# A change to a kernel

A Trainium2 kernel in Tile for eight cores. Each change is traced through the code before it is run; then its result is given, and at the end why.

## The reference

~~~python
import numpy as np
import jax
import jax.numpy as jnp
def _softmax(x, axis=-1):
    return jax.nn.softmax(x, axis=axis)
def _gelu(x):
    return jax.nn.gelu(x, approximate=True)
def _silu(x):
    return jax.nn.silu(x)
def _sigmoid(x):
    return jax.nn.sigmoid(x)
def _layernorm(x, axis=-1, eps=1e-05):
    m = jnp.mean(x, axis=axis, keepdims=True)
    v = jnp.var(x, axis=axis, keepdims=True)
    return (x - m) / jnp.sqrt(v + eps)
def _scatter_add(tgt, idx, src, axis=0):
    return tgt.at[idx].add(src)
def _segment_sum(src, seg, n):
    return jax.ops.segment_sum(src, seg, n)
kernel_name = 'mk_adaln_d1_jaxref_r8_395dfc'
def setup_float32(seed: int=0):
    np.random.seed(seed)
    _w = jnp.asarray
    def _L0_attn_setup():
        import jax, jax.numpy as jnp
        import numpy as np
        HEADS = 16
        KV_HEADS = 4
        DIM_HEAD = 64
        SCALE = DIM_HEAD ** (-0.5)
        def _rotate_half(x):
            x1, x2 = jnp.split(x, 2, axis=-1)
            return jnp.concatenate((-x2, x1), axis=-1)
        def _rope_freqs(n, d):
            inv_freq = 1.0 / 10000.0 ** (jnp.arange(0, d, 2, dtype=jnp.float32) / d)
            freqs = jnp.einsum('i,j->ij', jnp.arange(n, dtype=jnp.float32), inv_freq)
            return jnp.concatenate((freqs, freqs), axis=-1)
        key = jax.random.key(0)
        ks = jax.random.split(key, 4)
        b, n, dim = (2, 256, 128)
        inner = HEADS * DIM_HEAD
        s = dim ** (-0.5)
        return {'x': jax.random.normal(ks[0], (b, n, dim), jnp.float32), 'Wq': jax.random.normal(ks[1], (dim, inner), jnp.float32) * s, 'Wkv': jax.random.normal(ks[2], (dim, DIM_HEAD * KV_HEADS * 2), jnp.float32) * s, 'Wo': jax.random.normal(ks[3], (inner, dim), jnp.float32) * s, 'bo': jnp.zeros((dim,), jnp.float32)}
    _L0_attn_in = _L0_attn_setup()
    def _L0_ffn_setup():
        import jax, jax.numpy as jnp
        import numpy as np
        def _binarize(w):
            alpha = jax.lax.stop_gradient(jnp.mean(jnp.abs(w), axis=1, keepdims=True))
            bw = alpha * jnp.sign(w)
            return w + jax.lax.stop_gradient(bw - w)
        key = jax.random.key(0)
        k1, k2, k3, k4, k5 = jax.random.split(key, 5)
        D, H = (128, 512)
        x = jax.random.normal(k1, (64, 196, D), dtype=jnp.float32)
        w1 = jax.random.normal(k2, (H, D), dtype=jnp.float32) * 0.02
        b1 = jax.random.normal(k3, (H,), dtype=jnp.float32) * 0.02
        w2 = jax.random.normal(k4, (D, H), dtype=jnp.float32) * 0.02
        b2 = jax.random.normal(k5, (D,), dtype=jnp.float32) * 0.02
        return {'x': x, 'w1': w1, 'b1': b1, 'w2': w2, 'b2': b2}
    _L0_ffn_in = _L0_ffn_setup()
    _L0_c = _w((lambda *s: np.random.randn(*s).astype(np.float32) * 0.05)(16, 128))
    _L0_wmod = _w((lambda *s: np.random.randn(*s).astype(np.float32) * 0.05)(128, 6 * 128) * 128 ** (-0.5))
    _d = {'L0_attn_x': _L0_attn_in['x'], 'L0_attn_Wq': _L0_attn_in['Wq'], 'L0_attn_Wkv': _L0_attn_in['Wkv'], 'L0_attn_Wo': _L0_attn_in['Wo'], 'L0_attn_bo': _L0_attn_in['bo'], 'L0_ffn_w1': _L0_ffn_in['w1'], 'L0_ffn_b1': _L0_ffn_in['b1'], 'L0_ffn_w2': _L0_ffn_in['w2'], 'L0_ffn_b2': _L0_ffn_in['b2'], 'L0_c': _L0_c, 'L0_wmod': _L0_wmod}
    _x0 = _d['L0_attn_x']
    _d['L0_attn_x'] = jax.random.normal(jax.random.fold_in(jax.random.key(0), 1), (16, 256, 128), dtype=_x0.dtype)
    del _x0
    return _d
def reference_float32(L0_attn_x, L0_attn_Wq, L0_attn_Wkv, L0_attn_Wo, L0_attn_bo, L0_ffn_w1, L0_ffn_b1, L0_ffn_w2, L0_ffn_b2, L0_c, L0_wmod):
    def _L0_attn_ref(x, Wq, Wkv, Wo, bo):
        import jax, jax.numpy as jnp
        import numpy as np
        HEADS = 16
        KV_HEADS = 4
        DIM_HEAD = 64
        SCALE = DIM_HEAD ** (-0.5)
        def _rotate_half(x):
            x1, x2 = jnp.split(x, 2, axis=-1)
            return jnp.concatenate((-x2, x1), axis=-1)
        def _rope_freqs(n, d):
            inv_freq = 1.0 / 10000.0 ** (jnp.arange(0, d, 2, dtype=jnp.float32) / d)
            freqs = jnp.einsum('i,j->ij', jnp.arange(n, dtype=jnp.float32), inv_freq)
            return jnp.concatenate((freqs, freqs), axis=-1)
        b, n, dim = x.shape
        g = HEADS // KV_HEADS
        q = (x @ Wq).reshape(b, n, HEADS, DIM_HEAD).transpose(0, 2, 1, 3)
        kv = (x @ Wkv).reshape(b, n, 2 * KV_HEADS, DIM_HEAD)
        k = kv[:, :, :KV_HEADS].transpose(0, 2, 1, 3)
        v = kv[:, :, KV_HEADS:].transpose(0, 2, 1, 3)
        freqs = _rope_freqs(n, DIM_HEAD)
        cos, sin = (jnp.cos(freqs), jnp.sin(freqs))
        q = q * cos + _rotate_half(q) * sin
        k = k * cos + _rotate_half(k) * sin
        k = jnp.repeat(k, g, axis=1)
        v = jnp.repeat(v, g, axis=1)
        dots = jnp.einsum('bhid,bhjd->bhij', q, k) * SCALE
        attn = jax.nn.softmax(dots, axis=-1)
        out = jnp.einsum('bhij,bhjd->bhid', attn, v)
        out = out.transpose(0, 2, 1, 3).reshape(b, n, HEADS * DIM_HEAD)
        return out @ Wo + bo
    def _L0_ffn_ref(x, w1, b1, w2, b2):
        import jax, jax.numpy as jnp
        import numpy as np
        def _binarize(w):
            alpha = jax.lax.stop_gradient(jnp.mean(jnp.abs(w), axis=1, keepdims=True))
            bw = alpha * jnp.sign(w)
            return w + jax.lax.stop_gradient(bw - w)
        bw1 = _binarize(w1)
        h = jnp.einsum('bsd,hd->bsh', x, bw1) + b1
        h = jax.nn.gelu(h, approximate=False)
        bw2 = _binarize(w2)
        out = jnp.einsum('bsh,dh->bsd', h, bw2) + b2
        return out
    x = L0_attn_x
    mod = (_silu(L0_c) @ L0_wmod).reshape(L0_c.shape[0], 6, 1, -1)
    sa, ca, ga, sb, cb, gb = (mod[:, 0], mod[:, 1], mod[:, 2], mod[:, 3], mod[:, 4], mod[:, 5])
    ga = (2 * (ga >= 0) - 1) * jnp.maximum(jnp.abs(ga), 0.25)
    gb = (2 * (gb >= 0) - 1) * jnp.maximum(jnp.abs(gb), 0.25)
    h = _layernorm(x, axis=-1) * (1 + ca) + sa
    x = x + ga * _L0_attn_ref(h, L0_attn_Wq, L0_attn_Wkv, L0_attn_Wo, L0_attn_bo)
    h = _layernorm(x, axis=-1) * (1 + cb) + sb
    x = x + gb * _L0_ffn_ref(h, L0_ffn_w1, L0_ffn_b1, L0_ffn_w2, L0_ffn_b2)
    return x
_drawn_inputs = setup_float32
def setup_float32(seed=0):
    import zlib
    import numpy as np
    out = dict(_drawn_inputs(seed))
    spreads = {'L0_attn_bo': (0.0, 0.325)}
    factors = {'L0_ffn_w1': 6.708, 'L0_ffn_b1': 8.0, 'L0_ffn_w2': 6.502, 'L0_ffn_b2': 8.0}
    for name, (base, spread) in spreads.items():
        noise = np.random.default_rng([zlib.crc32(name.encode()), seed]).standard_normal(out[name].shape)
        drawn = base * np.exp(spread * noise) if base else spread * noise
        out[name] = jnp.asarray(drawn.astype(out[name].dtype))
    for name, factor in factors.items():
        out[name] = (out[name] * factor).astype(out[name].dtype)
    return out
def setup_inputs():
    return {k: jnp.asarray(v).astype(jnp.bfloat16) for k, v in setup_float32(0).items()}
def reference(**inputs):
    out = reference_float32(**{k: v.astype(jnp.float32) for k, v in inputs.items()})
    return jax.tree.map(lambda v: v.astype(jnp.bfloat16), out)
~~~

## The kernel

This version passes the check below. Lines that stand in the diff are not repeated here, as marked.

~~~python
import numpy as np
import ml_dtypes
import concourse.bass as bass
import concourse.tile as tile
from concourse import mybir
from concourse.libnrt import (
    PhysicalAddress,
    get_dma_mask_from_physical,
    logical_to_physical_core_id,
)
AF = mybir.ActivationFunctionType
OP = mybir.AluOpType
BF = mybir.dt.bfloat16
F32 = mybir.dt.float32
AX = mybir.AxisListType
EPS = 1e-5
# ... lines 17 to 27 stand in the diff
    return {"L0_attn_x": (mesh, None, None), "L0_c": (mesh, None)}
def _consts():
    ident = np.eye(128, dtype=np.float32)
    fold = np.zeros((128, 128), np.float32)
    for m in range(128):
        d = m if m < 64 else (m - 64 + 32) % 64
        fold[d, m] = 1.0
        fold[64 + (d + 32) % 64, m] = 1.0
    freq = 1.0 / 10000.0 ** (np.arange(0, 64, 2, dtype=np.float32) / 64)
    pos = np.array([2 * p + c for c in range(2) for p in range(128)], np.float32)
    ang = np.concatenate([freq, freq])[:, None] * pos[None, :]
    sign = np.where(np.arange(64) < 32, 1.0, -1.0)[:, None]
    table = np.concatenate([np.cos(ang), sign * np.sin(ang)], 0)
    return np.concatenate([ident, fold, table], 1).astype(ml_dtypes.bfloat16)
def kernel(tc, ins, outs):
    nc = tc.nc
    x, cin = ins["L0_attn_x"], ins["L0_c"]
    wq, wkv, wo = ins["L0_attn_Wq"], ins["L0_attn_Wkv"], ins["L0_attn_Wo"]
    w1, w2 = ins["L0_ffn_w1"], ins["L0_ffn_w2"]
    out = outs[0]
    cdram = nc.inline_tensor(_consts(), name="adaln_consts")
# ... lines 49 to 58 stand in the diff
        xb = [T([128, 2, 128], BF, f"x{b}") for b in range(2)]
        con = T([128, 512], BF, "con")
        cT = T([128, 2], BF, "cT")
        wmods = T([128, 768], BF, "wmods")
        wqs = [T([128, 4, 2, 64], BF, f"wqs{g}") for g in range(4)]
        wks = T([128, 4, 2, 64], BF, "wks")
        wvs = T([128, 256], BF, "wvs")
        wos = T([128, 8, 128], BF, "wos")
        w1s = T([128, 4, 128], BF, "w1s")
        w2s = T([128, 512], BF, "w2s")
        vec = T([128, 2], BF, "vec")
        b1c = T([128, 4], BF, "b1c")
        ones = T([128, 256], BF, "ones")
        epst = T([128, 1], F32, "epst")
        mhalf = T([128, 2], F32, "mhalf")
        ident, fold, rope = con[:, 0:128], con[:, 128:256], con[:, 256:512]
        def load_wq(eng, g, d):
            eng.dma_start(out=wqs[g][:, :, d, :], in_=wq[:, g * 256:(g + 1) * 256].rearrange("k (h e) -> k h e", h=4))
        def load_wk(eng, d):
            eng.dma_start(out=wks[:, :, d, :], in_=wkv[:, 0:256].rearrange("k (h e) -> k h e", h=4))
        nc.scalar.preload_act_table_set("natural_log_exp_and_others")
        nc.sync.dma_start(out=xb[0][:], in_=x[0].rearrange("(p c) d -> p c d", c=2))
        nc.scalar.dma_start(out=cT[:], in_=cin.rearrange("b d -> d b"), allow_slow_non_contiguous=True)
        nc.sync.dma_start(out=wmods[:], in_=ins["L0_wmod"][:, :])
        nc.scalar.dma_start(out=con[:], in_=cdram[:, :])
        load_wk(nc.sync, 0)
        load_wk(nc.scalar, 1)
        load_wq(nc.sync, 0, 0)
        load_wq(nc.sync, 0, 1)
        nc.gpsimd.dma_start(out=wvs[:], in_=wkv[:, 256:512])
        nc.gpsimd.dma_start(out=xb[1][:], in_=x[1].rearrange("(p c) d -> p c d", c=2))
        nc.gpsimd.dma_start(out=w1s[:], in_=w1.rearrange("(p c) d -> p c d", c=4))
        nc.gpsimd.dma_start(out=w2s[:], in_=w2[:, :])
        for g in (1, 2, 3):
            for d in range(2):
                load_wq(nc.sync, g, d)
        nc.sync.dma_start(out=wos[:], in_=wo.rearrange("(c p) d -> p c d", p=128))
        nc.sync.dma_start(out=vec[:, 0:1], in_=ins["L0_attn_bo"].rearrange("(p o) -> p o", o=1), allow_slow_non_contiguous=True)
        nc.sync.dma_start(out=vec[:, 1:2], in_=ins["L0_ffn_b2"].rearrange("(p o) -> p o", o=1), allow_slow_non_contiguous=True)
        nc.sync.dma_start(out=b1c[:], in_=ins["L0_ffn_b1"].rearrange("(p c) -> p c", c=4))
        ex = T([128, 2], F32, "ex")
        sc = T([128, 2], BF, "sc")
        mod = T([128, 6, 2], F32, "mod")
        ca1 = T([128, 2], F32, "ca1")
        cb1 = T([128, 2], F32, "cb1")
        xn = [T([128, 2, 128], BF, f"xn{b}") for b in range(2)]
        hT = [T([128, 256], BF, f"hT{b}") for b in range(2)]
        gcl = T([128, 2, 2], F32, "gcl")
        gt = T([128, 2, 2], F32, "gt")
        bgt = T([128, 2, 2], F32, "bgt")
        dg = T([128, 2, 3, 128], BF, "dg")
        gabc = T([128, 2, 128], BF, "gabc")
        wog = [T([128, 8, 128], BF, f"wog{b}") for b in range(2)]
        al = T([128, 5], F32, "al")
        ag = T([128, 2], F32, "ag")
        junk = T([128, 512], BF, "junk")
        sg1 = T([128, 4, 128], BF, "sg1")
        sg2 = T([128, 512], BF, "sg2")
        w1T = T([128, 512], BF, "w1T")
        w2T = [T([128, 4, 128], BF, f"w2T{b}") for b in range(2)]
        lg = [T([128, 2], F32, f"lg{b}") for b in range(2)]
# ... lines 120 to 126 stand in the diff
        qs = T([128, 8, 2, 4, 128], BF, "qs")
        ob = T([128, 8, 2, 256], BF, "ob")
        oT = T([128, 8, 2, 2, 128], BF, "oT")
        rcs = T([128, 8, 2, 4], F32, "rcs")
        mv = [T([128, 2, 2], F32, f"mv{b}") for b in range(2)]
        st = [T([128, 2, 6], F32, f"st{b}") for b in range(2)]
        rs = [T([128, 2], F32, f"rs{b}") for b in range(2)]
        mvt = [T([128, 2], F32, f"mvt{j}") for j in range(4)]
        stt = [T([128, 6], F32, f"stt{j}") for j in range(4)]
        rst = [T([128, 1], F32, f"rst{j}") for j in range(4)]
        vet = [T([128, 1], F32, f"vet{j}") for j in range(4)]
        x1 = [T([128, 128], F32, f"x1{j}") for j in range(4)]
        h2 = [T([128, 128], BF, f"h2{j}") for j in range(4)]
        h2T = [T([128, 128], BF, f"h2T{j}") for j in range(4)]
# ... lines 141 to 149 stand in the diff
            else:
                nc.vector.tensor_copy(out=out, in_=in_)
        def op_stat(e, b):
            for c in range(2):
                nc.vector.bn_stats(out=st[b][:, c, :], in_=xb[b][:, c, :])
            for c in range(2):
                nc.vector.bn_aggr(out=mv[b][:, c, :], in_=st[b][:, c, :])
        def op_rs(e, b):
            nc.scalar.activation(out=lg[b][:], in_=mv[b][:, :, 1], func=AF.Ln, bias=epst[:, 0:1])
            nc.scalar.activation(out=rs[b][:], in_=lg[b][:], func=AF.Exp, scale=-0.5)
        def op_xn(e, b):
            eng = nc.gpsimd if e == "G" else nc.vector
# ... lines 162 to 168 stand in the diff
            nc.vector.tensor_scalar(out=hT[b][:], in0=ps.pop(("tx", b))[:], scalar1=ca1[:, b:b + 1], scalar2=mod[:, 0, b:b + 1], op0=OP.mult, op1=OP.add)
        def op_mex(e):
            nc.scalar.activation(out=ex[:], in_=cT[:], func=AF.Exp, scale=-1.0)
        def op_msl(e):
            nc.vector.tensor_scalar_add(out=ex[:], in0=ex[:], scalar1=1.0)
# ... lines 174 to 180 stand in the diff
            mps = ps.pop("mm")
# ... lines 182 to 200 stand in the diff
            copy(e, va[:, 4 * b:4 * b + 4, :, 0:64], ps.pop(("vp", b))[:].rearrange("p k (g d) -> p g k d", g=4))
        def rope4(qc):
# ... lines 203 to 209 stand in the diff
            nc.vector.tensor_mul(out=qs[:, bg, qc], in0=ps.pop(("q", bg, qc))[:], in1=rope4(qc))
        def op_ra(e, bg, qc):
            qa = ps["qa", bg, qc] = wrk.tile([128, 4, 128], BF, name="qa", tag="qa", bufs=4)
# ... lines 213 to 231 stand in the diff
            nc.vector.tensor_mul(
                out=ob[:, bg, qc].rearrange("p (h d) -> p h d", h=4),
                in0=ps.pop(("p", bg, qc))[:, :, 0:64], in1=rcs[:, bg, qc].unsqueeze(2).to_broadcast([128, 4, 64]))
        def op_na(e, bg, qc):
            oa = ps["oa", bg, qc] = wrk.tile([128, 4, 64], BF, name="oa", tag="oa", bufs=4)
            nc.scalar.copy(out=oa[:], in_=ps["p", bg, qc][:, :, 0:64])
        def op_ng(e, bg, qc):
            nc.gpsimd.tensor_mul(
# ... lines 240 to 250 stand in the diff
        def op_oc(e, bg, n, qc):
# ... lines 252 to 266 stand in the diff
            nc.vector.tensor_scalar_add(out=vet[ch][:], in0=mvt[ch][:, 1:2], scalar1=EPS)
        def op_xc(e, ch):
            copy(e, x1[ch][:], ps["w", ch][:])
        def op_pw(e, ch):
            nc.gpsimd.tensor_tensor(out=rst[ch][:], in0=vet[ch][:], in1=mhalf[:, 0:1], op=OP.pow)
        def op_h2(e, ch):
# ... lines 273 to 288 stand in the diff
                nc.tensor.matmul(out=ps["hp", ch][:, k, :], lhsT=w1T[:, k * 128:(k + 1) * 128], rhs=h2T[ch][:], start=False, stop=k == 3)
# ... lines 290 to 297 stand in the diff
                nc.tensor.matmul(out=ps["f", ch][:], lhsT=hg[ch][:, k, :], rhs=w2T[ch // 2][:, k, :], start=False, stop=k == 3)
        def op_fin(e, ch):
            nc.vector.tensor_add(out=fin[:, ch * 128:(ch + 1) * 128], in0=ps.pop(("f", ch))[:], in1=x1[ch][:])
        def op_ck(e):
            r = rcs[:].rearrange("p s q h -> p (s q h)")
# ... lines 303 to 313 stand in the diff
            for i, j in ((0, 2), (1, 5)):
                nc.gpsimd.tensor_scalar(out=gt[:, i, :], in0=mod[:, j, :], scalar1=0.0, scalar2=2.0, op0=OP.is_ge, op1=OP.mult)
            nc.gpsimd.tensor_scalar_add(out=gt[:], in0=gt[:], scalar1=-1.0)
            for i, j in ((0, 2), (1, 5)):
                nc.gpsimd.tensor_mul(out=gcl[:, i, :], in0=gt[:, i, :], in1=mod[:, j, :])
            nc.gpsimd.tensor_scalar_max(out=gcl[:], in0=gcl[:], scalar1=0.25)
            nc.gpsimd.tensor_mul(out=gcl[:], in0=gcl[:], in1=gt[:])
        def diag(j, b, col):
            nc.gpsimd.tensor_scalar(out=dg[:, b, j, :], in0=ident, scalar1=col, scalar2=0.0, op0=OP.mult, op1=OP.add)
        def op_dga(e):
# ... lines 324 to 330 stand in the diff
        def op_wog(e, b):
            nc.gpsimd.tensor_mul(out=wog[b][:], in0=wos[:], in1=gabc[:, b, :].unsqueeze(1).to_broadcast([128, 8, 128]))
        def op_bgd(e):
            for i in range(2):
                nc.gpsimd.tensor_scalar(out=bgt[:, i, :], in0=gcl[:, i, :], scalar1=vec[:, i:i + 1], scalar2=None, op0=OP.mult)
            for b in range(2):
                diag(1, b, bgt[:, 0, b:b + 1])
                diag(2, b, bgt[:, 1, b:b + 1])
        def op_ab1(e):
            if e == "A":
                for c in range(4):
                    nc.scalar.activation(out=junk[:, c * 128:(c + 1) * 128], in_=w1s[:, c, :], func=AF.Abs, accum_out=al[:, c:c + 1])
            else:
                nc.vector.tensor_reduce(out=al[:, 0:4], in_=w1s[:], axis=AX.X, op=OP.add, apply_absolute_value=True)
        def op_ab2(e):
            if e == "A":
                nc.scalar.activation(out=junk[:], in_=w2s[:], func=AF.Abs, accum_out=al[:, 4:5])
            else:
                nc.vector.tensor_reduce(out=al[:, 4:5], in_=w2s[:], axis=AX.X, op=OP.add, apply_absolute_value=True)
        def op_sg1(e):
            nc.scalar.sign(out=sg1[:], in_=w1s[:])
        def op_sg2(e):
            nc.scalar.sign(out=sg2[:], in_=w2s[:])
        def op_al(e):
            for c in range(4):
                nc.gpsimd.tensor_scalar(out=sg1[:, c, :], in0=sg1[:, c, :], scalar1=al[:, c:c + 1], scalar2=1.0 / 128, op0=OP.mult, op1=OP.mult)
        def op_ag(e):
            nc.gpsimd.tensor_scalar(out=ag[:], in0=gcl[:, 1, :], scalar1=al[:, 4:5], scalar2=1.0 / 512, op0=OP.mult, op1=OP.mult)
# ... lines 359 to 371 stand in the diff
            copy(e, w2T[b][:].rearrange("p c d -> p (c d)"), ps.pop(("tw2", b))[:])
        table = {}
        for b in range(2):
            for n, f in (("stat", op_stat), ("rs", op_rs), ("xn", op_xn), ("tx", op_tx), ("ht", op_ht), ("vp", op_vp), ("vc", op_vc),
# ... lines 376 to 382 stand in the diff
                         ("hb", op_hb), ("hp", op_hp), ("gl", op_gl), ("fb", op_fb), ("f", op_f), ("fin", op_fin)):
                table[f"{n}{ch}"] = (f, ch)
        for bg in range(8):
            for qc in range(2):
# ... lines 387 to 395 stand in the diff
        for k in range(8):
            table[f"fl{k}"] = (op_fl,)
        for n, f in (("mex", op_mex), ("msl", op_msl), ("mm", op_mm), ("mcp", op_mcp), ("tbl", op_tbl), ("ck", op_ck), ("bp", op_bp), ("bs", op_bs),
# ... lines 399 to 405 stand in the diff
            nc.vector.memset(ones[:], 1.0)
            nc.vector.memset(epst[:], EPS)
# ... lines 408 to 425 stand in the diff
                    nc.vector.tensor_reduce(out=mx[:], in_=sx[:], axis=AX.X, op=OP.max)
                    nc.vector.tensor_scalar_mul(out=mx[:], in0=mx[:], scalar1=-0.125)
# ... lines 428 to 440 stand in the diff
                    rx = wrk.tile([128, 2], F32, name="rx", tag="rx")
                    nc.vector.reciprocal(out=rx[:], in_=ox[:, :, 64])
# ... lines 443 to 458 stand in the diff
                op_xc("V", ch)
                op_pw("G", ch)
# ... lines 461 to 476 stand in the diff
                r = arm.logical % 8
                base = arm.logical - r
                src = int(arm) % 128
                dst = logical_to_physical_core_id(base, arm.node_id_4)
                if r == 0:
                    tot = 0
                    for q in range(1, 8):
                        s = logical_to_physical_core_id(base + q, arm.node_id_4)
                        tot += bin(get_dma_mask_from_physical(s, dst)).count("1")
                    cc.wait_entry_barrier(synchronizes=[land[:, 1:8, :]])
                    pairs = out.rearrange("(r b) (p c) d -> b p r (c d)", b=2, c=2)
                    nc.sync.dma_start(out=pairs[0][:, 0, :], in_=land[:, 0, 0:256])
                    cc.wait_inc(recv[0], tot, acquire=[land[:, 1:8, 0:256]])
                    nc.sync.dma_start(out=pairs[0][:, 1:8, :], in_=land[:, 1:8, 0:256])
                    cc.wait_inc(recv[1], 2 * tot, acquire=[land[:, 1:8, 256:512]])
                    nc.sync.dma_start(out=pairs[1], in_=land[:, :, 256:512])
                else:
                    pa = PhysicalAddress.from_phys(dst, node_id=arm.node_id_4)
                    mask = get_dma_mask_from_physical(src, dst)
                    for lo, hi, sem in ((0, 256, recv[0]), (256, 384, recv[1]), (384, 512, recv[1])):
                        cc.remote_dma(land[:, r, lo:hi], fin[:, lo:hi], remote_sem=sem, pid=pa.pnc, routing_id=pa.rid, dma_engine_mask=mask)
~~~

## The check

Each version is built for the chip and then run in the instruction-level simulator with its race detector on. The run must end, and the outputs must be finite and agree with the reference within bounds. A version can fail by a data race, a semaphore race, a deadlock, NaN or inf, wrong values, a read of memory that it has not written, or a refusal by the build. The simulator fills memory that was never written with NaN and refuses most reads of bytes that still belong to an earlier tile. Tile gives a tile its slot at its first write; tiles of one tag take their slots in the order in which the code first writes them, while other ready work may be reordered; a deadlock over slots is found when the kernel is built. The race detector takes semaphore waits and drains, with what follows from them, as order. Queue order serves between TensorE's matmuls and transposes, except in the row-tile case below; on another engine it does not order a compute instruction's write after an earlier compute instruction's read, whatever the distance. It also counts as data races, when nothing orders them, two engines on one PSUM bank and 32-partition quadrant, reads included; two matmuls from different row tiles of one tiling mode into one bank and quadrant; and two Pool instructions in which different Q7 cores both read or both write the same 16 partitions, the cores being counted from each operand's start partition. A wait on an engine's compute instruction covers its earlier compute instructions. Most reads of SBUF or PSUM bytes last written under another tensor's name are refused, padding included.

## Change 1, to the kernel above

~~~diff
--- before.py
+++ after.py
@@ -17,11 +17,35 @@
 LO, HI = 1e-20, 1e20
 ET = mybir.EngineType
 ORDER = """
-stat0:V mex:A msl:V mm:P fl0:P rs0:A xn0:V mcp:V gate:G dga:G cb1:G tx0:P fl2:P fl3:P ht0:V q0.1:P ra0.1:A stat1:V rs1:A sg2:A q0.0:P r0.0:V fl1:P u0_0:P ur0_0:V u0_1:P ur0_1:V u0_23:P ur0_23:V gap:P gabc:A q1.1:P ra1.1:A q1.0:P r1.0:V q2.1:P r2.1:V sg1:A kp0_23:P xn1:G tx1:P ht1:V q2.0:P r2.0:V kc0_23:A s2.1.1:P e2.1.1:A q3.1:P r3.1:V rg0.1:G q3.0:P ra3.0:A rg3.0:G ab1:V al:G q4.0:P ra4.0:A rg4.0:G s2.1.0:P e2.1.0:A u1_23:P ur1_23:V u1_01:P ur1_01:V s3.1.0:P e3.1.0:A q7.0:P r7.0:V s3.1.1:P e3.1.1:A kp1_23:P kc1_23:V s3.0.1:P e3.0.1:A ab2:V ag:G vp0:P vc0:A s3.0.0:P e3.0.0:A q6.0:P r6.0:V s2.0.1:P e2.0.1:A vp1:P vc1:V p3.1:P rc3.1:V rg1.1:G kp0_0:P kc0_0:A s2.0.0:P e2.0.0:A p3.0:P rc3.0:V nm3.0:V s7.0.0:P e7.0.0:A kp0_1:P kc0_1:V q5.0:P r5.0:V s0.1.1:P e0.1.1:A q5.1:P r5.1:V s0.0.1:P e0.0.1:A p2.0:P rc2.0:V nm2.0:V s0.0.0:P e0.0.0:A w2a0:G tw20:P cw20:V s0.1.0:P e0.1.0:A kp1_01:P kc1_01:V s1.0.0:P e1.0.0:A wog0:G q7.1:P r7.1:V s1.0.1:P e1.0.1:A na3.1:A ng3.1:G p0.0:P rc0.0:V nm0.0:V s1.1.1:P e1.1.1:A s4.0.1:P e4.0.1:A q6.1:P r6.1:V q4.1:P r4.1:V s1.1.0:P e1.1.0:A tw1:P s5.0.0:P e5.0.0:A p1.0:P rc1.0:V na1.0:A w2a1:G s5.0.1:P e5.0.1:A cw1:V p1.1:P rc1.1:V na1.1:A s4.0.0:P e4.0.0:A tw21:P cw21:V p2.1:P rc2.1:V nm2.1:V s6.0.1:P e6.0.1:A p5.0:P rc5.0:V na5.0:A t2.0+:P oc2.0+:V wog1:G s6.0.0:P e6.0.0:A p4.0:P s7.0.1:P e7.0.1:A ng1.1:G rc4.0:V nm4.0:V t2.1+:P oc2.1+:V s7.1.0:P e7.1.0:A p6.0:P rc6.0:V nm6.0:V s5.1.0:P e5.1.0:A ng5.0:G t4.0+:P oc4.0+:V s4.1.0:P e4.1.0:A p0.1:P s5.1.1:P e5.1.1:A ng1.0:G t0.0+:P oc0.0+:V p7.0:P rc7.0:V nm7.0:V s4.1.1:P e4.1.1:A bgd:G wb0:P wo2.0+:P t1.1:P oc1.1:A s6.1.0:P e6.1.0:A rc0.1:V nm0.1:V p5.1:P rc5.1:V na5.1:A ng5.1:G s6.1.1:P e6.1.1:A t0.1:P oc0.1:V p4.1:P rc4.1:V nm4.1:V s7.1.1:P e7.1.1:A tbl:A t6.0+:P oc6.0+:V wo0.0+:P st2_0:V pw0:G xc0:A p6.1:P rc6.1:V nm6.1:V wb2:P wo6.0+:P wo4.0+:P p7.1:P rc7.1:V na7.1:A ng7.1:G t4.1+:P oc4.1+:A st2_2:V pw2:G xc2:A wb1:P wo1.1:P wo2.1+:P wo0.1:P hb2:P h2_0:V t2_0:P fb0:P st2_1:V xc1:A pw1:G hh0:V wb3:P wo4.1+:P t6.1+:P h2_1:G ck:V hb0:P hp0:P h2_2:V oc6.1+:V bp:P bs:V t2_2:P wo6.1+:P hh2:V t2_1:P hp2:P st2_3:V pw3:G hh1:V gl0:A f0:P fin0:V hb1:P xc3:A h2_3:V hp1:P fb2:P fb1:P gl2:A f2:P fin2:V hb3:P t2_3:P hh3:V gl1:A f1:P LOAD fin1:V fb3:P IF hp3:P gl3:A f3:P fin3:V
+stat0:V mex:A msl:V mm:P@0 fl0:P@0 fl1:P@1 rs0:A xn0:V tx0:P@1 fl2:P@0 mcp:V gate:G ht0:V dga:G stat1:V rs1:A
+fl3:P@1 u0_0:P@0 ur0_0:V u0_1:P@1 ur0_1:V q0.0:P@0 ra0.0:A rg0.0:G vp0:P@1 xn1:V tx1:P@0 vc0:A ab2:A ab1:V
+gap:P@1 gabc:A q1.1:P@0 sg2:A ht1:V u1_23:P@1 r1.1:V ur1_23:V kd1_23:D q2.0:P@0 r2.0:V sg1:A q1.0:P@1 r1.0:V
+ag:G kd0_0:D ka0_0:G s0.0.1:P@0 u1_01:P@0 ur1_01:V e0.0.1:A s0.0.0:P@1 e0.0.0:A q0.1:P@1 r0.1:V w2a0:G
+tw20:P@0 cw20:A q2.1:P@0 r2.1:V kd0_1:D ka0_1:G s1.0.1:P@0 e1.0.1:A s1.0.0:P@1 e1.0.0:A wog0:G u0_23:P@1
+ur0_23:V p0.0:P@0 q3.1:P@0 r3.1:V s1.1.0:P@0 e1.1.0:A s1.1.1:P@1 e1.1.1:A q4.0:P@1 ra4.0:A rc0.0:V nm0.0:V
+p1.0:P@1 rc1.0:V kp0_23:P@0 kc0_23:V ka1_23:G s0.1.0:P@0 e0.1.0:A p1.1:P@0 rc1.1:V nm1.1:V s0.1.1:P@1 e0.1.1:A
+q4.1:P@1 r4.1:V q7.0:P@0 r7.0:V na1.0:A s3.1.0:P@0 e3.1.0:A al:G tw1:P@1 cw1:V s2.1.1:P@1 e2.1.1:A q5.1:P@1
+ra5.1:A p0.1:P@0 rc0.1:V nm0.1:V s3.1.1:P@0 e3.1.1:A q6.1:P@0 r6.1:V s2.1.0:P@1 e2.1.0:A ng1.0:G t0.0+:P@0
+oc0.0+:V q5.0:P@1 r5.0:V s2.0.1:P@0 q6.0:P@0 r6.0:V e2.0.1:A s6.1.0:P@1 e6.1.0:A p2.1:P@1 rc2.1:V rg4.0:G
+s2.0.0:P@0 e2.0.0:A rg5.1:G q7.1:P@1 ra7.1:A p3.1:P@0 rc3.1:V nm3.1:V q3.0:P@0 r3.0:V kd1_01:D ka1_01:G
+s5.1.0:P@1 e5.1.0:A s4.1.0:P@0 e4.1.0:A vp1:P@1 vc1:A t0.1+:P@1 s3.0.0:P@1 e3.0.0:A nm2.1:V t2.1+:P@0
+s3.0.1:P@0 e3.0.1:A p2.0:P@0 bgd:G wb1:P@0 s5.0.1:P@1 e5.0.1:A oc2.1+:V wo2.1+:P p3.0:P@1 s5.0.0:P@0 e5.0.0:A
+oc0.1+:V wo0.1+:P s4.0.1:P@1 e4.0.1:A rc2.0:V nm2.0:V wb0:P@1 wo0.0+:P rg7.1:G s4.1.1:P@0 e4.1.1:A rc3.0:V
+nm3.0:V st2_1:V xc1:V p5.0:P@0 rc5.0:V nm5.0:V s6.0.1:P@1 e6.0.1:A t2.0+:P@0 oc2.0+:V s6.0.0:P@0 e6.0.0:A
+wog1:G p4.1:P@1 rc4.1:V nm4.1:V s6.1.1:P@1 e6.1.1:A wo2.0+:P st2_0:V pw1:G h2_1:G t2_1:P@1 s5.1.1:P@0 e5.1.1:A
+p6.0:P@0 rc6.0:V nm6.0:V xc0:A s7.0.0:P@1 e7.0.0:A p6.1:P@1 rc6.1:V nm6.1:V s4.0.0:P@0 e4.0.0:A p5.1:P@0
+t6.0:P@0 oc6.0:A s7.1.1:P@1 e7.1.1:A rc5.1:V nm5.1:V wb3:P@0 s7.1.0:P@0 e7.1.0:A cb1:G hh1:V p4.0:P@1 rc4.0:V
+na4.0:A pw0:G h2_0:G t2_0:P@0 hh0:V t6.1:P@1 oc6.1:V ph7.1.1:P@0 rch7.1.1:V nmh7.1.1:V s7.0.1:P@1 hb1:P@0
+ph7.1.0:P@1 rch7.1.0:V nmh7.1.0:V t4.1+:P@0 oc4.1+:V wo6.1:P ph7.0.0:P@0 rch7.0.0:V ng4.0:G t4.0+:P@1 oc4.0+:V
+e7.0.1:A tbl:A ph7.0.1:P@1 rch7.0.1:V hb2:P@1 nmh7.0.0:V th7.1.0:P@0 och7.1.0:A hp1:P gl1:A th7.1.1:P@1
+wb2:P@1 wo4.1+:P nmh7.0.1:V th7.0.1:P@0 och7.0.1:A woh7.1.0:P och7.1.1:V woh7.1.1:P th7.0.0:P@1 och7.0.0:A
+wo4.0+:P wo6.0:P ck:V bp:P@0 st2_3:V pw3:G woh7.0.1:P woh7.0.0:P st2_2:V pw2:G hb0:P@0 hp0:P bs:V fb1:P@0 f1:P
+xc3:A h2_3:V t2_3:P@1 fin1:V fb0:P@1 LOAD w2a1:G gl0:A f0:P xc2:A h2_2:V t2_2:P@0 fb2:P@0 hh3:V fin0:V hh2:V
+hb3:P@0 tw21:P@1 cw21:V fb3:P@1 IF hp2:P hp3:P gl2:A f2:P fin2:V gl3:A f3:P fin3:V
 """.split()
 GUARD_ENGINES = [ET.PE, ET.Activation, ET.DVE, ET.Pool, ET.SP]
 WARM = 13
-TAILS = 3
+BEFORE = [0, 1]
 COMPUTE = {ET.PE, ET.Activation, ET.DVE, ET.Pool}
 def input_shard_spec():
     mesh = ("core_a", "core_b", "hbm")
@@ -49,10 +73,7 @@
     with (
         tc.sbuf_pool(name="cst", bufs=1) as cst,
         tc.sbuf_pool(name="wrk", bufs=2) as wrk,
-        tc.psum_pool(name="ps_s", bufs=2) as ps_s,
-        tc.psum_pool(name="ps_m", bufs=3) as ps_m,
-        tc.psum_pool(name="ps_o", bufs=2) as ps_o,
-        tc.psum_pool(name="ps_t", bufs=1) as ps_t,
+        tc.psum_pool(name="ps", bufs=1) as psp,
     ):
         def T(shape, dt, name):
             return cst.tile(shape, dt, name=name)
@@ -120,7 +141,6 @@
         w2a = [T([128, 512], BF, f"w2a{b}") for b in range(2)]
         cl = T([128, 64], F32, "cl")
         bad = T([128, 64], BF, "bad")
-        bs = T([1, 1], F32, "bs")
         flag = T([1, 1], mybir.dt.int32, "flag")
         kk = T([128, 8, 256], BF, "kk")
         va = T([128, 8, 2, 65], BF, "va")
@@ -141,9 +161,12 @@
         hg = [T([128, 4, 128], BF, f"hg{j}") for j in range(4)]
         land = T([128, 8, 512], BF, "land")
         fin = land[:, 0, :]
+        slot = [""]
+        def PS(cls, shape, dt, name):
+            return psp.tile(shape, dt, name=name, tag=cls + slot[0])
         ps = {}
         pTs = {}
-        left = [4] * 4
+        left = [8] * 4
         def copy(e, out, in_):
             if e == "A":
                 nc.scalar.copy(out=out, in_=in_)
@@ -162,7 +185,7 @@
             for c in range(2):
                 eng.tensor_scalar(out=xn[b][:, c, :], in0=xb[b][:, c, :], scalar1=mv[b][:, c, 0:1], scalar2=rs[b][:, c:c + 1], op0=OP.subtract, op1=OP.mult)
         def op_tx(e, b):
-            tp = ps["tx", b] = ps_t.tile([128, 256], BF, name="tp", tag="t")
+            tp = ps["tx", b] = PS("t", [128, 256], BF, "tp")
             for c in range(2):
                 nc.tensor.transpose(out=tp[:, c * 128:(c + 1) * 128], in_=xn[b][:, c, :], identity=ident)
         def op_ht(e, b):
@@ -174,7 +197,7 @@
             nc.vector.reciprocal(out=ex[:], in_=ex[:])
             nc.vector.tensor_mul(out=sc[:], in0=ex[:], in1=cT[:])
         def op_mm(e):
-            mps = ps["mm"] = ps_t.tile([128, 6, 2], F32, name="mps", tag="t")
+            mps = ps["mm"] = PS("t", [128, 6, 2], F32, "mps")
             for j in range(6):
                 nc.tensor.matmul(out=mps[:, j, :], lhsT=wmods[:, j * 128:(j + 1) * 128], rhs=sc[:], start=True, stop=True)
         def op_mcp(e):
@@ -182,19 +205,27 @@
             nc.vector.tensor_scalar_add(out=ca1[:], in0=mps[:, 1, :], scalar1=1.0)
             nc.vector.tensor_copy(out=mod[:], in_=mps[:])
         def op_u(e, b, g0, n):
-            u = ps["u", b, g0] = ps_m.tile([128, n, 256], F32, name="u", tag="m")
+            u = ps["u", b, g0] = PS("m", [128, n, 256], F32, "u")
             for k in range(n):
                 nc.tensor.matmul(out=u[:, k, :], lhsT=wks[:, g0 + k].rearrange("p d e -> p (d e)"), rhs=hT[b][:], start=True, stop=True)
         def op_ur(e, b, g0, n):
             ur = ps["ur", b, g0] = wrk.tile([128, n, 256], BF, name="ur", tag="ur", bufs=5)
             nc.vector.tensor_mul(out=ur[:], in0=ps.pop(("u", b, g0))[:], in1=rope.unsqueeze(1).to_broadcast([128, n, 256]))
         def op_kp(e, b, g0, n):
-            kp = ps["kp", b, g0] = ps_m.tile([128, n, 256], F32, name="kp", tag="m")
+            kp = ps["kp", b, g0] = PS("m", [128, n, 256], F32, "kp")
             nc.tensor.matmul(out=kp[:], lhsT=fold, rhs=ps.pop(("ur", b, g0))[:], start=True, stop=True)
+        def op_kd(e, b, g0, n):
+            ur = ps["ur", b, g0]
+            us = ps["us", b, g0] = wrk.tile([128, n, 256], BF, name="us", tag="us", bufs=4)
+            nc.sync.dma_start(out=us[0:64], in_=ur[64:128])
+            nc.sync.dma_start(out=us[64:128], in_=ur[0:64])
+        def op_ka(e, b, g0, n):
+            eng = nc.gpsimd if e == "G" else nc.vector
+            eng.tensor_add(out=kk[:, 4 * b + g0:4 * b + g0 + n, :], in0=ps.pop(("ur", b, g0))[:], in1=ps.pop(("us", b, g0))[:])
         def op_kc(e, b, g0, n):
             copy(e, kk[:, 4 * b + g0:4 * b + g0 + n, :], ps.pop(("kp", b, g0))[:])
         def op_vp(e, b):
-            vp = ps["vp", b] = ps_m.tile([128, 2, 256], F32, name="vp", tag="m")
+            vp = ps["vp", b] = PS("m", [128, 2, 256], F32, "vp")
             for kc in range(2):
                 nc.tensor.matmul(out=vp[:, kc, :], lhsT=hT[b][:, kc * 128:(kc + 1) * 128], rhs=wvs[:], start=True, stop=True)
         def op_vc(e, b):
@@ -203,7 +234,7 @@
             return rope[:, qc * 128:(qc + 1) * 128].unsqueeze(1).to_broadcast([128, 4, 128])
         def op_q(e, bg, qc):
             b, g = divmod(bg, 4)
-            qp = ps["q", bg, qc] = ps_m.tile([128, 4, 128], F32, name="qp", tag="m")
+            qp = ps["q", bg, qc] = PS("m", [128, 4, 128], F32, "qp")
             for h in range(4):
                 nc.tensor.matmul(out=qp[:, h, :], lhsT=wqs[g][:, h].rearrange("p d e -> p (d e)"), rhs=hT[b][:, qc * 128:(qc + 1) * 128], start=True, stop=True)
         def op_r(e, bg, qc):
@@ -213,19 +244,40 @@
             nc.scalar.copy(out=qa[:], in_=ps.pop(("q", bg, qc))[:])
         def op_rg(e, bg, qc):
             nc.gpsimd.tensor_mul(out=qs[:, bg, qc], in0=ps.pop(("qa", bg, qc))[:], in1=rope4(qc))
-        def op_s(e, bg, qc, kc):
+        def op_s(e, bg, qc, j):
             if (bg, qc) not in pTs:
-                pTs[bg, qc] = wrk.tile([128, 2, 4, 128], BF, name="pT", tag="pT", bufs=16)
-            sp = ps["s", bg, qc, kc] = ps_s.tile([128, 512], F32, name="sp", tag="s")
-            nc.tensor.matmul(out=sp[:], lhsT=kk[:, bg, kc * 128:(kc + 1) * 128], rhs=qs[:, bg, qc].rearrange("p h q -> p (h q)"), start=True, stop=True)
-        def op_e(e, bg, qc, kc):
-            nc.scalar.activation(out=pTs[bg, qc][:, kc].rearrange("p h q -> p (h q)"), in_=ps.pop(("s", bg, qc, kc))[:], func=AF.Exp, scale=0.125)
+                pTs[bg, qc] = wrk.tile([128, 2, 2, 2, 128], BF, name="pT", tag="pT", bufs=16)
+            sp = ps["s", bg, qc, j] = PS("s", [128, 2, 256], F32, "sp")
+            for kc in range(2):
+                nc.tensor.matmul(out=sp[:, kc, :], lhsT=kk[:, bg, kc * 128:(kc + 1) * 128], rhs=qs[:, bg, qc, 2 * j:2 * j + 2].rearrange("p h q -> p (h q)"), start=True, stop=True)
+        def op_e(e, bg, qc, j):
+            nc.scalar.activation(out=pTs[bg, qc][:, j].rearrange("p k h q -> p (k h q)"), in_=ps.pop(("s", bg, qc, j))[:].rearrange("p k n -> p (k n)"), func=AF.Exp, scale=0.125)
+        def heads(op, bg, qc, hs):
+            pT = pTs[bg, qc]
+            for i, h in enumerate(hs):
+                for kc in range(2):
+                    nc.tensor.matmul(out=op[:, i, :], lhsT=pT[:, h // 2, kc, h % 2, :], rhs=va[:, bg, kc, :], start=kc == 0, stop=kc == 1)
         def op_p(e, bg, qc):
-            pT = pTs.pop((bg, qc))
-            op = ps["p", bg, qc] = ps_o.tile([128, 4, 65], F32, name="op", tag="o")
-            for h in range(4):
-                for kc in range(2):
-                    nc.tensor.matmul(out=op[:, h, :], lhsT=pT[:, kc, h, :], rhs=va[:, bg, kc, :], start=kc == 0, stop=kc == 1)
+            op = ps["p", bg, qc] = PS("o", [128, 4, 65], F32, "op")
+            heads(op, bg, qc, range(4))
+        def op_ph(e, bg, qc, j):
+            op = ps["ph", bg, qc, j] = PS("o", [128, 2, 65], F32, "op")
+            heads(op, bg, qc, (2 * j, 2 * j + 1))
+        def op_rch(e, bg, qc, j):
+            nc.vector.reciprocal(out=rcs[:, bg, qc, 2 * j:2 * j + 2], in_=ps["ph", bg, qc, j][:, :, 64])
+        def op_nmh(e, bg, qc, j):
+            nc.vector.tensor_mul(
+                out=ob[:, bg, qc, j * 128:(j + 1) * 128].rearrange("p (h d) -> p h d", h=2),
+                in0=ps.pop(("ph", bg, qc, j))[:, :, 0:64], in1=rcs[:, bg, qc, 2 * j:2 * j + 2].unsqueeze(2).to_broadcast([128, 2, 64]))
+        def op_th(e, bg, qc, j):
+            tp = ps["th", bg, qc, j] = PS("t", [128, 128], BF, "tp")
+            nc.tensor.transpose(out=tp[:], in_=ob[:, bg, qc, j * 128:(j + 1) * 128], identity=ident)
+        def op_och(e, bg, qc, j):
+            copy(e, oT[:, bg, qc, j, :], ps.pop(("th", bg, qc, j))[:])
+        def op_woh(e, bg, qc, j):
+            b, g = divmod(bg, 4)
+            left[2 * b + qc] -= 1
+            nc.tensor.matmul(out=ps["w", 2 * b + qc][:], lhsT=oT[:, bg, qc, j, :], rhs=wog[b][:, 2 * g + j, :], start=False, stop=left[2 * b + qc] == 0)
         def op_rc(e, bg, qc):
             nc.vector.reciprocal(out=rcs[:, bg, qc], in_=ps["p", bg, qc][:, :, 64])
         def op_nm(e, bg, qc):
@@ -240,11 +292,11 @@
                 out=ob[:, bg, qc].rearrange("p (h d) -> p h d", h=4),
                 in0=ps.pop(("oa", bg, qc))[:], in1=rcs[:, bg, qc].unsqueeze(2).to_broadcast([128, 4, 64]))
         def op_fl(e, n=1):
-            warm = ps_o.tile([128, 256], F32, name="warm", tag="o")
+            warm = PS("o", [128, 256], F32, "warm")
             for _ in range(n):
                 nc.tensor.matmul(out=warm[:], lhsT=ones[:, 0:128], rhs=ones[:], start=True, stop=True)
         def op_t(e, bg, n, qc):
-            tp = ps["t", bg, qc] = ps_t.tile([128, n, 2, 128], BF, name="tp", tag="t")
+            tp = ps["t", bg, qc] = PS("t", [128, n, 2, 128], BF, "tp")
             for k in range(n):
                 for j in range(2):
                     nc.tensor.transpose(out=tp[:, k, j, :], in_=ob[:, bg + k, qc, j * 128:(j + 1) * 128], identity=ident)
@@ -252,15 +304,15 @@
             copy(e, oT[:, bg:bg + n, qc], ps.pop(("t", bg, qc))[:])
         def op_wb(e, ch):
             b, qc = divmod(ch, 2)
-            wp = ps["w", ch] = ps_m.tile([128, 128], F32, name="wp", tag="m")
+            wp = ps["w", ch] = PS("m", [128, 128], F32, "wp")
             nc.tensor.matmul(out=wp[:], lhsT=ones[:, 0:128], rhs=dg[:, b, 1, :], start=True, stop=False)
             nc.tensor.matmul(out=wp[:], lhsT=ident, rhs=xb[b][:, qc, :], start=False, stop=False)
         def op_wo(e, bg, n, qc):
             for k in range(bg, bg + n):
                 b, g = divmod(k, 4)
-                left[2 * b + qc] -= 1
                 for j in range(2):
-                    nc.tensor.matmul(out=ps["w", 2 * b + qc][:], lhsT=oT[:, k, qc, j, :], rhs=wog[b][:, 2 * g + j, :], start=False, stop=j == 1 and left[2 * b + qc] == 0)
+                    left[2 * b + qc] -= 1
+                    nc.tensor.matmul(out=ps["w", 2 * b + qc][:], lhsT=oT[:, k, qc, j, :], rhs=wog[b][:, 2 * g + j, :], start=False, stop=left[2 * b + qc] == 0)
         def op_st2(e, ch):
             nc.vector.bn_stats(out=stt[ch][:], in_=ps["w", ch][:])
             nc.vector.bn_aggr(out=mvt[ch][:], in_=stt[ch][:])
@@ -273,16 +325,15 @@
             eng = nc.gpsimd if e == "G" else nc.vector
             eng.tensor_scalar(out=h2[ch][:], in0=x1[ch][:], scalar1=mvt[ch][:, 0:1], scalar2=rst[ch][:, 0:1], op0=OP.subtract, op1=OP.mult)
         def op_t2(e, ch):
-            tp = ps["t2", ch] = ps_t.tile([128, 128], BF, name="tp2", tag="t")
+            tp = ps["t2", ch] = PS("t", [128, 128], BF, "tp2")
             nc.tensor.transpose(out=tp[:], in_=h2[ch][:], identity=ident)
         def op_hh(e, ch):
             b = ch // 2
             nc.vector.tensor_scalar(out=h2T[ch][:], in0=ps.pop(("t2", ch))[:], scalar1=cb1[:, b:b + 1], scalar2=mod[:, 3, b:b + 1], op0=OP.mult, op1=OP.add)
         def op_tbl(e):
-            pass
+            nc.scalar.preload_act_table_set("gelu_and_others")
         def op_hb(e, ch):
-            pool, tag = (ps_s, "s") if e == "P" else (ps_m, "m")
-            hp = ps["hp", ch] = pool.tile([128, 4, 128], F32, name="hp", tag=tag)
+            hp = ps["hp", ch] = PS("s" if e == "P" else "m", [128, 4, 128], F32, "hp")
             nc.tensor.matmul(out=hp[:], lhsT=ident, rhs=b1c[:].unsqueeze(2).to_broadcast([128, 4, 128]), start=True, stop=False)
         def op_hp(e, ch):
             for k in range(4):
@@ -290,8 +341,7 @@
         def op_gl(e, ch):
             nc.scalar.activation(out=hg[ch][:], in_=ps.pop(("hp", ch))[:], func=AF.Gelu)
         def op_fb(e, ch):
-            pool, tag = (ps_o, "o") if e == "P" else (ps_m, "m")
-            fp = ps["f", ch] = pool.tile([128, 128], F32, name="fp", tag=tag)
+            fp = ps["f", ch] = PS("o" if e == "P" else "m", [128, 128], F32, "fp")
             nc.tensor.matmul(out=fp[:], lhsT=ones[:, 0:128], rhs=dg[:, ch // 2, 2, :], start=True, stop=False)
         def op_f(e, ch):
             for k in range(4):
@@ -303,11 +353,10 @@
             nc.vector.tensor_scalar(out=cl[:], in0=r, scalar1=LO, scalar2=HI, op0=OP.max, op1=OP.min)
             nc.vector.tensor_tensor(out=bad[:], in0=cl[:], in1=r, op=OP.not_equal)
         def op_bp(e):
-            bp = ps["bp"] = ps_t.tile([128, 64], F32, name="bp", tag="t")
+            bp = ps["bp"] = PS("t", [128, 64], F32, "bp")
             nc.tensor.matmul(out=bp[:], lhsT=ones[:, 0:128], rhs=bad[:], start=True, stop=True)
         def op_bs(e):
-            nc.vector.tensor_reduce(out=bs[:], in_=ps.pop("bp")[0:1, :], axis=AX.X, op=OP.add)
-            nc.vector.tensor_copy(out=flag[:], in_=bs[:])
+            nc.vector.tensor_reduce(out=flag[:], in_=ps.pop("bp")[0:1, :], axis=AX.X, op=OP.max)
         def op_cb1(e):
             nc.gpsimd.tensor_scalar_add(out=cb1[:], in0=mod[:, 4, :], scalar1=1.0)
         def op_gate(e):
@@ -324,7 +373,7 @@
             for b in range(2):
                 diag(0, b, gcl[:, 0, b:b + 1])
         def op_gap(e):
-            gap = ps["gap"] = ps_t.tile([128, 2, 128], F32, name="gap", tag="t")
+            gap = ps["gap"] = PS("t", [128, 2, 128], F32, "gap")
             nc.tensor.matmul(out=gap[:], lhsT=ones[:, 0:128], rhs=dg[:, :, 0, :], start=True, stop=True)
         def op_gabc(e):
             copy(e, gabc[:], ps.pop("gap")[:])
@@ -359,13 +408,13 @@
         def op_w2a(e, b):
             nc.gpsimd.tensor_scalar(out=w2a[b][:], in0=sg2[:], scalar1=ag[:, b:b + 1], scalar2=0.0, op0=OP.mult, op1=OP.add)
         def op_tw1(e):
-            tw = ps["tw1"] = ps_t.tile([128, 512], BF, name="tw", tag="t")
+            tw = ps["tw1"] = PS("t", [128, 512], BF, "tw")
             for c in range(4):
                 nc.tensor.transpose(out=tw[:, c * 128:(c + 1) * 128], in_=sg1[:, c, :], identity=ident)
         def op_cw1(e):
             copy(e, w1T[:], ps.pop("tw1")[:])
         def op_tw2(e, b):
-            tw = ps["tw2", b] = ps_t.tile([128, 512], BF, name="tw", tag="t")
+            tw = ps["tw2", b] = PS("t", [128, 512], BF, "tw")
             for c in range(4):
                 nc.tensor.transpose(out=tw[:, c * 128:(c + 1) * 128], in_=w2a[b][:].rearrange("d (p c) -> d c p", c=4)[:, c, :], identity=ident)
         def op_cw2(e, b):
@@ -376,7 +425,7 @@
                          ("wog", op_wog), ("w2a", op_w2a), ("tw2", op_tw2), ("cw2", op_cw2)):
                 table[f"{n}{b}"] = (f, b)
             for g in ("0", "1", "01", "23", "2", "3"):
-                for n, f in (("u", op_u), ("ur", op_ur), ("kp", op_kp), ("kc", op_kc)):
+                for n, f in (("u", op_u), ("ur", op_ur), ("kp", op_kp), ("kc", op_kc), ("kd", op_kd), ("ka", op_ka)):
                     table[f"{n}{b}_{g}"] = (f, b, int(g[0]), len(g))
         for ch in range(4):
             for n, f in (("wb", op_wb), ("st2_", op_st2), ("xc", op_xc), ("pw", op_pw), ("h2_", op_h2), ("t2_", op_t2), ("hh", op_hh),
@@ -387,9 +436,9 @@
                 u = f"{bg}.{qc}"
                 for n, f in (("q", op_q), ("r", op_r), ("p", op_p), ("rc", op_rc), ("nm", op_nm), ("ra", op_ra), ("rg", op_rg), ("na", op_na), ("ng", op_ng)):
                     table[n + u] = (f, bg, qc)
-                for kc in range(2):
-                    table[f"s{u}.{kc}"] = (op_s, bg, qc, kc)
-                    table[f"e{u}.{kc}"] = (op_e, bg, qc, kc)
+                for j in range(2):
+                    for n, f in (("s", op_s), ("e", op_e), ("ph", op_ph), ("rch", op_rch), ("nmh", op_nmh), ("th", op_th), ("och", op_och), ("woh", op_woh)):
+                        table[f"{n}{u}.{j}"] = (f, bg, qc, j)
                 for n, f in (("t", op_t), ("oc", op_oc), ("wo", op_wo)):
                     table[n + u] = (f, bg, 1, qc)
                     table[n + u + "+"] = (f, bg, 2, qc)
@@ -399,7 +448,9 @@
                      ("cb1", op_cb1), ("gate", op_gate), ("dga", op_dga), ("gap", op_gap), ("gabc", op_gabc), ("bgd", op_bgd), ("ab1", op_ab1), ("ab2", op_ab2),
                      ("sg1", op_sg1), ("sg2", op_sg2), ("al", op_al), ("ag", op_ag), ("tw1", op_tw1), ("cw1", op_cw1)):
             table[n] = (f,)
-        def run(name, e):
+        def run(item):
+            name, eng = item.split(":")
+            e, _, slot[0] = eng.partition("@")
             f, *args = table[name]
             f(e, *args)
         with tc.manual_schedule(engines=COMPUTE):
@@ -408,18 +459,20 @@
             nc.gpsimd.memset(mhalf[:], -0.5)
             for b in range(2):
                 nc.gpsimd.memset(va[:, 4 * b:4 * b + 4, :, 64:65], 1.0)
+            slot[0] = "0"
             op_fl("P", WARM)
             cut = ORDER.index("IF")
             for item in ORDER[:cut]:
                 if item == "LOAD":
                     vals = nc.values_load(flag[0:1, 0:1], engines=GUARD_ENGINES, min_val=0, max_val=8192)
                 else:
-                    run(*item.split(":"))
+                    run(item)
         def exact_group(bg):
+            slot[0] = "0"
             one = bass.ds(bg, 1)
             for qc in range(2):
                 for hp in range(2):
-                    sx = ps_m.tile([128, 2, 256], F32, name="sx", tag="m")
+                    sx = PS("m", [128, 2, 256], F32, "sx")
                     for h in range(2):
                         nc.tensor.matmul(out=sx[:, h, :], lhsT=qs[:, one, qc, 2 * hp + h, :].rearrange("p o q -> p (o q)"), rhs=kk[:, one, :].rearrange("p o k -> p (o k)"), start=True, stop=True)
                     mx = wrk.tile([128, 2], F32, name="mx", tag="mx")
@@ -428,13 +481,13 @@
                     pq = wrk.tile([128, 2, 256], BF, name="pq", tag="pq")
                     for h in range(2):
                         nc.scalar.activation(out=pq[:, h, :], in_=sx[:, h, :], func=AF.Exp, scale=0.125, bias=mx[:, h:h + 1])
-                    tp = ps_t.tile([128, 2, 2, 128], BF, name="tx", tag="t")
+                    tp = PS("t", [128, 2, 2, 128], BF, "tx")
                     for h in range(2):
                         for kc in range(2):
                             nc.tensor.transpose(out=tp[:, h, kc, :], in_=pq[:, h, kc * 128:(kc + 1) * 128], identity=ident)
                     pt = wrk.tile([128, 2, 2, 128], BF, name="pt", tag="pt")
                     nc.vector.tensor_copy(out=pt[:], in_=tp[:])
-                    ox = ps_m.tile([128, 2, 65], F32, name="ox", tag="m")
+                    ox = psp.tile([128, 2, 65], F32, name="ox", tag="m1")
                     for h in range(2):
                         for kc in range(2):
                             nc.tensor.matmul(out=ox[:, h, :], lhsT=pt[:, h, kc, :], rhs=va[:, one, kc, :].rearrange("p o d -> p (o d)"), start=kc == 0, stop=kc == 1)
@@ -443,16 +496,17 @@
                     nc.vector.tensor_mul(
                         out=ob[:, one, qc, hp * 128:(hp + 1) * 128].rearrange("p o (h d) -> p (o h) d", h=2),
                         in0=ox[:, :, 0:64], in1=rx[:].unsqueeze(2).to_broadcast([128, 2, 64]))
-                tt = ps_t.tile([128, 2, 128], BF, name="tt", tag="t")
+                tt = PS("t", [128, 2, 128], BF, "tt")
                 for j in range(2):
                     nc.tensor.transpose(out=tt[:, j, :], in_=ob[:, one, qc, j * 128:(j + 1) * 128].rearrange("p o q -> p (o q)"), identity=ident)
                 nc.vector.tensor_copy(out=oT[:, one, qc].rearrange("p o j q -> p (o j) q"), in_=tt[:])
         with tc.If(vals > 0):
             with tc.For_i(0, 8, 1) as bg:
                 exact_group(bg)
+            slot[0] = "0"
             for ch in range(4):
                 b, qc = divmod(ch, 2)
-                left[ch] = 4
+                left[ch] = 8
                 op_wb("P", ch)
                 op_wo("P", 4 * b, 4, qc)
                 op_st2("V", ch)
@@ -461,16 +515,18 @@
                 op_h2("V", ch)
                 op_t2("P", ch)
                 op_hh("V", ch)
-            for ch in range(TAILS):
+            for ch in BEFORE:
+                slot[0] = "1"
                 op_hb("X", ch)
                 op_hp("P", ch)
                 op_gl("A", ch)
+                slot[0] = "0"
                 op_fb("X", ch)
                 op_f("P", ch)
                 op_fin("V", ch)
         with tc.manual_schedule(engines=COMPUTE):
             for item in ORDER[cut + 1:]:
-                run(*item.split(":"))
+                run(item)
         with tc.collective(replica_groups=[list(range(8))], shared_outs=[land[:, 1:8, :]], sems=2) as cc:
             recv = cc.sems
             for arm in tc.SwitchCoreId([ET.Pool, ET.SP], n=128):
~~~

### Trace

1. Hunks in order.
- ORDER: rewritten, with `@0`/`@1` slots; TAILS becomes `BEFORE = [0, 1]`.
- PSUM: four pools become one `psp`, bufs=1, tags class+slot.
- `bs` tile removed; `left` starts at 8.
- `PS` replaces the pool calls in tx, mm, u, kp, vp, q, fl, t, wb, t2, hb, fb, bp, gap, tw1, tw2.
- New `op_kd`/`op_ka` (tags ur, us; output kk).
- `op_s`/`op_e` split by head pair j instead of kc; pT becomes [128,2,2,2,128].
- New ph, rch, nmh, th, och, woh.
- `op_tbl` preloads the gelu set; `op_bs` reduces straight into int32 `flag`.
- `run` parses the slot; the guarded arm takes t0, m0, m1.

2. Does PSUM fit? The classes are t, m, s, o, each with slots 0 and 1: eight tags, each tile at most 2 KiB (`[128,4,128]` F32 = 2048 bytes). That is eight banks. An allocating item without `@` would make a ninth tag; every tx, mm, u, kp, vp, q, s, p, ph, t, th, t2, wb, hb, fb, fl, bp, gap and tw item carries one. In the arm `slot[0]` is set explicitly and `ox` names `m1`. Eight banks it is.

3. With one buffer per tag, does any tile wait for a release issued later?
- m0: u0_0/ur0_0, q0.0/ra0.0, q1.1/r1.1, q2.0/r2.0, q2.1/r2.1, q3.1/r3.1, kp0_23/kc0_23, q7.0/r7.0, q6.1, q6.0, q3.0, then wb1 until xc1, then wb3 until xc3.
- m1: u0_1, vp0/vc0, u1_23, q1.0, u1_01, q0.1, u0_23, q4.0/ra4.0, q4.1, q5.1/ra5.1, q5.0, q7.1/ra7.1, vp1/vc1, wb0 until xc0, wb2 until xc2.
Each reader stands before the next writer.

4. The other tags.
- t0: mm, tx1, tw20, t0.0+, t2.1+, t2.0+, t6.0, t2_0/hh0, t4.1+, th7.1.0, th7.0.1, bp/bs, t2_2/hh2.
- t1: tx0, gap, tw1, t0.1+, t2_1/hh1, t6.1/oc6.1, t4.0+, th7.1.1, th7.0.0, t2_3/hh3, tw21.
- s0 ends e7.1.0, hb1/gl1, hb0/gl0, hb3; s1 ends e7.1.1, s7.0.1/e7.0.1, hb2.
- o0: p0.0, p1.1, p0.1, p3.1, p2.0, p5.0, p6.0, p5.1, ph7.1.1, ph7.0.0, fb2. o1: p1.0 until na1.0, p2.1, p3.0, p4.1, p6.1, p4.0 until na4.0, ph7.1.0, ph7.0.1, and later fb tiles through fin0 before fb3.
At IF, s0, s1, o0 and o1 hold the opened hb/fb groups, while the arm needs only t0, m0 and m1, all read out by then. No slot cycle appears.

5. Is the score layout consistent? `sp` is [kc, 2 heads x 128]; `op_e` stores it at `pTs[:, j]` as (k h q). `heads` reads `pT[:, h // 2, kc, h % 2, :]`: h=0 gives j=0, item 0; h=3 gives j=1, item 1. For ph with j=1 the heads 2 and 3 land in op columns 0 and 1, and nmh writes `ob[..., 128:256]`. That matches.

6. Accumulation counts: chunk 3 starts at 8, and wo6.1 takes 2 (6), wo4.1+ takes 4 (2), the two woh take 1 each (0), so stop falls on the last. Chunk 2: wo4.0+ (4), wo6.0 (2), two woh (0). Chunks 0 and 1 take two `+` items each. The arm resets to 8 and `op_wo` with n=4 subtracts 8. These close.

7. Is the new K path the same sum as `kp`? The fold constant reads `fold[d, m] = 1.0` and `fold[64 + (d + 32) % 64, m] = 1.0`, with d=m for m<64 and `(m - 64 + 32) % 64` above. So kp gives, for m=0, ur[0]+ur[96]; for m=40, ur[40]+ur[72]; for m=64 (d=32), ur[32]+ur[64].
The new copies are `us[0:64], in_=ur[64:128]` and `us[64:128], in_=ur[0:64]`, and `op_ka` adds ur and us. For m=0 that is ur[0]+ur[64]; for m=40, ur[40]+ur[104]; for m=64, ur[64]+ur[0]. The partners differ by the 32-row rotation.

8. Could the rotation be supplied elsewhere? `load_wk` fills `wks[:, :, d, :]` from the same `wkv[:, 0:256]` for d=0 and d=1, so u row m is k[m % 64] in both halves. `ur = u * rope`, and `table` is cos over 64 rows then sign*sin over 64 rows, unpermuted. Thus ur[0]=k0·cos, ur[64]=k0·sin, ur[96]=-k32·sin. The reference wants k0·cos - k32·sin, which is ur[0]+ur[96]. The new row holds k0·(cos+sin): no rotate-half at all. Nothing printed swaps the 32-row blocks.

9. Does the query side make up for it? qs rows are q·cos and q·sign·sin, unfolded. Against the new kk the two halves sum to q_d k_d (cos a + s sin a)(cos b + s sin b), whose diagonal part cos(a-b) is right. It carries an extra s·sin(a+b) term and loses the q_d k_(d+32) cross terms. At position 0 all is right, but low-frequency indices have sin of order one across 256 positions, so the scores change at their own order. ORDER uses kd/ka for 0_0, 0_1, 1_23 and 1_01; only 0_23 keeps kp. Six of eight batch-groups are wrong, and the softmax stays finite, so the guard on reciprocal sums has no cause to fire; even then `exact_group` reads the same kk.

10. Are kd and ka legal? The DMA moves 64 partitions SBUF to SBUF on sync; us gets both halves before `tensor_add` on Pool, all bf16 in SBUF. ur has 5 buffers for 5 tiles, us 4 for 4. Tile supplies the waits. Nothing earlier fails here.

11. Remaining places. `tbl` stands after e7.0.1 and before gl1; any later Exp is in the arm, where, as the Trainium skill says of ScalarE, a compiler pass puts a load before each activation needing one. `op_bs` takes a max of PSUM counts into int32, whole numbers and positive if any is bad. h2T, w1T (cw1) and w2T[0] (cw20) are written before hp and f; w2T[1] comes from cw21 before IF and f2. No unwritten read is found.

12. Weighing: slots, accumulation and operands close. The half swap in `op_kd` is wrong on every schedule: `us[0:64], in_=ur[64:128]` misses the 32-row rotation that `fold` contains. The attention branch is gated by at least 0.25 and passes through the second layer norm and the FFN, so the finite error should exceed the bounds. The doubt left is how wide they are. Forecast: wrong values.

Verdict before the run: it gives wrong values (chance of passing: 7 in 100).

### Result

The version gave wrong values.

~~~text
AssertionError: relative error 5.174337e-02 > 2e-2
assert 0.051743365418004145 < 0.02
~~~

## Trying a fix

Step 7 found it: relative error 5.174337e-02 exceeds 2e-2 because op_kd swaps 64-row halves where fold also rotates by 32. Row m of us must hold ur[64 + (m + 32) % 64] below 64 and ur[(m - 32) % 64] above, which four 32-row copies supply.

~~~diff
--- before.py
+++ after.py
@@ -218,6 +218,8 @@
             ur = ps["ur", b, g0]
             us = ps["us", b, g0] = wrk.tile([128, n, 256], BF, name="us", tag="us", bufs=4)
-            nc.sync.dma_start(out=us[0:64], in_=ur[64:128])
-            nc.sync.dma_start(out=us[64:128], in_=ur[0:64])
+            nc.sync.dma_start(out=us[0:32], in_=ur[96:128])
+            nc.sync.dma_start(out=us[32:64], in_=ur[64:96])
+            nc.sync.dma_start(out=us[64:96], in_=ur[32:64])
+            nc.sync.dma_start(out=us[96:128], in_=ur[0:32])
         def op_ka(e, b, g0, n):
             eng = nc.gpsimd if e == "G" else nc.vector
~~~

The four copies reverse the 32-row blocks, so op_ka gives ur[0]+ur[96], ur[40]+ur[72] and ur[64]+ur[32], the sums that fold gives. Every row of us is still written once before the add, and Tile supplies the waits. Tiles and slots stay as they were; only the copies in flight double, from eight to sixteen. The remaining risk is a second fault that the wrong scores hid, which steps 2 to 6 make unlikely. Chance of passing: 90 in 100.

The patched version passed the check.

The run confirms the four copies; the patched version was not run on a chip. The patch cures the fault and gives up no part of the change: the split K path stays, and only `op_kd` is altered. The forecast's "the copies in flight double, from eight to sixteen" misnames a total: four kd items issue sixteen copies in all, and how many overlap is not shown.

## Why change 1 failed

The rule that decides is the code's own: with `table` and the query side left as they are, a replacement for the `fold` matmul must add, for each output row, the same rows of `ur` that `fold` adds. In the kernel before the change every K group went through `fold`, which held the rotation.

A chip would compute the same wrong sums from the half exchange, since the copies name those rows (not run).

The trace in hindsight. Steps 7 and 8 decided it; the six of eight groups in step 9 and the buffer counts 5 and 4 in step 10 recount as stated.

Three details are false. Step 3 lists u1_01 under m1, but ORDER has `u1_01:P@0`; r2.0 stands before u1_01, and ur1_01 before q2.1, the next writer of m0, so the conclusion holds. In step 4 the list "ph7.0.0, fb2" for o0 omits fb1, which ORDER gives as `fb1:P@0`; `fin1:V` stands before `fb2:P@0`, so that conclusion holds too. The lists for o0 and o1 also leave out the `fl` tiles, which nothing reads, so they change nothing. In step 9 "low-frequency indices have sin of order one" is the wrong way round: the lowest frequency is about 1.3e-4, so its angle at position 255 is only about 0.03, and it is the high frequencies, at the low indices (1 at index 0), whose sin is of order one; the scores still change at their own order.

The open doubt of step 12, how wide the bounds are, is settled: the error exceeded them. Steps 2 to 6, 10 and 11 found no other fault, and the patched version, which differs only in these copies, agrees with that.

To carry over. When a constant matmul that folds rotary halves is replaced by partition-moving copies and an add, work out the source row for one row in each 32-row block from the constant matrix and compare it with the copies.
